# A change to a kernel

A Trainium2 kernel in Tile. Each change is traced through the code before it is run; then its result is given, and at the end why.

## The inputs

From the reference program:

~~~python
kernel_name = 'mk_adj_preln_d4_adj_256_4adb9f'
~~~

The reference program's inputs, by name, type and shape:

~~~text
x: float32 [128, 64, 256]
adj: float32 [64, 64]
L0_gnn_W1: float32 [512, 256]
L0_gnn_b1: float32 [512]
L0_gnn_g1: float32 [512]
L0_gnn_be1: float32 [512]
L0_gnn_W2: float32 [256, 512]
L0_gnn_b2: float32 [256]
L0_gnn_g2: float32 [256]
L0_gnn_be2: float32 [256]
L1_gnn_W1: float32 [256, 128]
L1_gnn_b1: float32 [128]
L1_gnn_W2: float32 [128, 256]
L1_gnn_b2: float32 [256]
L2_gnn_Wg0: float32 [256, 256]
L2_gnn_bg0: float32 [256]
L2_gnn_Wg1: float32 [256, 256]
L2_gnn_bg1: float32 [256]
L2_gnn_Wih: float32 [4, 1024, 256]
L2_gnn_Whh: float32 [4, 1024, 256]
L2_gnn_bih: float32 [4, 1024]
L2_gnn_bhh: float32 [4, 1024]
L3_gnn_W_lin: float32 [256, 256]
L3_gnn_W_val: float32 [256, 256]
L3_gnn_a: float32 [4, 64]
L3_gnn_W_out: float32 [256, 256]
L3_gnn_src: int32 [512]
L3_gnn_dst: int32 [512]
~~~

## The kernel

This version passes the check below. Parts that the changes do not touch are left out, as marked.

~~~python
from contextlib import ExitStack
import concourse.bass as bass
import concourse.tile as tile
from concourse import mybir
from concourse.masks import make_identity
from concourse._compat import with_exitstack
F32 = mybir.dt.float32
I32 = mybir.dt.int32
AF = mybir.ActivationFunctionType
ALU = mybir.AluOpType
AX = mybir.AxisListType
PSUM = bass.MemoryType.PSUM
# ... lines 13 to 18 left out
class Ops:
# ... lines 20 to 22 left out
    def tt(self, o, a, b, op):
        self.v.tensor_tensor(o, a, b, op=op)
    def add(self, o, a, b):
        self.tt(o, a, b, ALU.add)
    def sub(self, o, a, b):
        self.tt(o, a, b, ALU.subtract)
    def mul(self, o, a, b):
        self.tt(o, a, b, ALU.mult)
    def ts(self, o, a, s1, op0, s2=None, op1=None):
        if op1 is None:
            self.v.tensor_scalar(o, a, s1, None, op0=op0)
        else:
            self.v.tensor_scalar(o, a, s1, s2, op0=op0, op1=op1)
    def stt(self, o, a, s, b, op0, op1, acc=None):
        if acc is None:
            self.v.scalar_tensor_tensor(o, a, s, b, op0=op0, op1=op1)
        else:
            self.v.scalar_tensor_tensor(o, a, s, b, op0=op0, op1=op1, accum_out=acc)
# ... lines 41 to 46 left out
    def copy(self, o, a):
        self.v.tensor_copy(o, a)
    def recip(self, o, a):
        self.v.reciprocal(o, a)
def halve(sq):
    return dict(s1=0.0, op0=ALU.is_ge, s2=0.5, op1=ALU.subtract)
class Eig:
# ... lines 54 to 57 left out
        self.ps = ctx.enter_context(tc.tile_pool(name="eigps", bufs=2, space=PSUM))
        self.tiles = {}
    def t(self, name, *shape, dt=F32):
        key = (name, shape)
        if key not in self.tiles:
            n = "e_" + name + "_" + "_".join(map(str, shape))
            self.tiles[key] = self.pool.tile([64, *shape], dt, name=n)
        return self.tiles[key]
    def psum(self, n):
        return self.ps.tile([64, n], F32, name="eps")
# ... lines 68 to 96 left out
        self.J = t("J", 64)
        nc.gpsimd.iota(self.J[:], pattern=[[1, 64]], base=0, channel_multiplier=0,
                       allow_small_or_imprecise_dtypes=True)
        self.P = t("P", 1)
# ... lines 101 to 114 left out
        self.R = t("R", 1)
# ... lines 116 to 127 left out
    def tridiagonal(self, S):
        o, nc, t = self.o, self.nc, self.t
        ident = self.k.ident[:64, :64]
        AQ = t("AQ", 128)
        A, QT = AQ[:, 0:64], AQ[:, 64:128]
        o.copy(A, S)
        o.copy(QT, ident)
        E = t("E", 64)
# ... lines 136 to 138 left out
        ssq, h, q, b, nz, den, kap, uc, pu, hk, nwc, nuc, nku = (
            t("h_" + x, 1) for x in "ssq h q b nz den kap uc pu hk nwc nuc nku".split())
        nc.vector.memset(u[:], 0.0)
        for i in range(62):
# ... lines 143 to 146 left out
            rest = u[:, i + 2:64]
# ... lines 148 to 162 left out
            R = self.mm(uc[:].to_broadcast([64, 64]), AQ[:])
# ... lines 164 to 177 left out
        D = t("D", 64)
        self.row_of(D[:], dc[:])
        return D, E, QT
    def split(self, D, E):
# ... lines 182 to 250 left out
        NB, kq, bq = t("NB", 4), t("kq", 4), t("bq", 4)
# ... lines 252 to 313 left out
    def sweep(self):
        o, nc, t = self.o, self.nc, self.t
        L = self.leaf
# ... lines 317 to 400 left out
        C, S = s16("C"), s16("S")
# ... lines 402 to 405 left out
        sm1, df2, tb, tb2, q2, rt1, rt2, cs, k, qt, cond, rn, c1, sn, swap = (
            s1("b_" + s) for s in "sm df tb tb2 q rt1 rt2 cs k qt cond rn c1 sn swap".split())
# ... lines 408 to 413 left out
        o.ts(q2[:], sm1[:], **halve(0))
# ... lines 415 to 422 left out
        o.ts(q[:], df2[:], **halve(0))
        o.stt(cs[:], q[:], rt, df2[:], ALU.mult, ALU.add)
        o.ts(qt[:], tb[:], **halve(0))
        o.ts(x[:], cs[:], cs[:], ALU.mult)
        o.tt(cond[:], x[:], tb2[:], ALU.is_gt)
# ... lines 428 to 435 left out
        o.tt(swap[:], q2[:], q[:], ALU.is_equal)
# ... lines 437 to 442 left out
        o.cp(S[:], OM[:], sn[:].to_broadcast([64, 16]))
        o.cp(C[:], OM[:], c1[:].to_broadcast([64, 16]))
# ... lines 445 to 453 left out
        o.cp(d, OM[:], rt1[:].to_broadcast([64, 16]))
        o.cp(d[:, 1:16], OM[:, 0:15], rt2[:].to_broadcast([64, 15]))
# ... lines 456 to 458 left out
        o.cp(e, OL[:], x[:].to_broadcast([64, 16]))
# ... lines 460 to 469 left out
    def leaves(self, DE, n):
# ... lines 471 to 474 left out
        left, li = t("left", 1), t("lefti", 1, dt=I32)
        o.ts(left[:], self.leaf["l"][:], 64.0, ALU.is_lt)
        p = self.mm(self.ones[:], left[:])
# ... lines 478 to 488 left out
        o.ts(oh[:], self.J[:, 0:16], self.R[:], ALU.is_equal)
# ... lines 490 to 497 left out
    def merge(self, QT, lam, w, rho, N):
        o, nc, t = self.o, self.nc, self.t
        ident = self.k.ident[:64, :64]
        J = self.J
# ... lines 502 to 504 left out
        DR, lt, eq, P = s64("DR"), s64("lt"), s64("eq"), s64("P")
        self.row_of(DR[:], lam[:])
        o.ts(lt[:], DR[:], lam[:], ALU.is_lt)
        o.stt(eq[:], DR[:], lam[:], self.below[:], ALU.is_equal, ALU.mult)
# ... lines 509 to 513 left out
        o.ts(P[:], J[:], rank[:], ALU.is_equal)
        X = t("X", N, 4)
        for f, lhsT in ((0, QT[:]), (1, lam[:].to_broadcast([64, 64]))):
# ... lines 517 to 526 left out
        o.copy(X[:, :, 3], J[:, 0:N])
        az, NS, RM, DEF = (t("m_" + x, N) for x in "az NS RM DEF".split())
# ... lines 529 to 533 left out
        o.tt(tol[:], tol[:], x[:], ALU.max)
        o.ts(tol[:], tol[:], 8.0 * EPS, ALU.mult)
        o.ts(az[:], az[:], rho, ALU.mult)
        o.ts(NS[:], az[:], tol[:], ALU.is_gt)
# ... lines 538 to 540 left out
        CUR, NP, NN = t("CUR", 4), t("NP", 3), t("NN", 3)
        h, dt, tz, rot, u, c, s, c2, s2, a = (s1("d_" + x) for x in "h dt tz rot u c s c2 s2 a".split())
        MK = t("m_MK", N)
        nc.vector.memset(CUR[:], 0.0)
        nc.vector.memset(NP[:], 0.0)
        o.cp(CUR[:], NS[:, 0:1].to_broadcast([64, 4]), X[:, 0, :])
        for j in range(1, N):
            qc, dc, zc = (CUR[:, i:i + 1] for i in range(3))
            qn, dn, zn = (X[:, j, i:i + 1] for i in range(3))
            o.ts(h[:], zc, zc, ALU.mult, TINY, ALU.max)
            o.stt(h[:], zn, zn, h[:], ALU.mult, ALU.add)
            o.sub(dt[:], dn, dc)
            o.stt(tz[:], zn, zc, dt[:], ALU.mult, ALU.mult)
# ... lines 554 to 559 left out
            o.ts(s[:], zc, u[:], ALU.mult, 2.0, ALU.mult)
            o.ts(a[:], qn, s[:], ALU.mult)
            o.stt(NP[:, 0:1], qc, c[:], a[:], ALU.mult, ALU.subtract)
# ... lines 563 to 571 left out
            o.cp(X[:, j, 0:3], rot[:].to_broadcast([64, 3]), NN[:])
            o.ts(MK[:], J[:, 0:N], CUR[:, 3:4], ALU.is_equal, rot[:], ALU.mult)
            o.cp(X[:, :, 0:3], MK[:, :, None].to_broadcast([64, N, 3]), NP[:, None, :].to_broadcast([64, N, 3]))
            o.tt(DEF[:], DEF[:], MK[:], ALU.max)
            o.cp(CUR[:], NS[:, j:j + 1].to_broadcast([64, 4]), X[:, j, :])
        wide, R3 = t("m_wide", 3, 64), t("m_R3", 3, 64)
        self.widen(wide[:, 0, :], X[:, :, 1], N)
        self.widen(wide[:, 1, :], X[:, :, 2], N)
        self.widen(wide[:, 2, :], DEF[:], N)
        p = self.mm(self.FIRST[N][:].to_broadcast([64, 64]), wide[:].rearrange("p a b -> p (a b)"))
# ... lines 582 to 597 left out
        dn, last, gap, hi, rz, f, right, sg, org = (s1("s_" + x) for x in "dn last gap hi rz f right sg org".split())
# ... lines 599 to 601 left out
        o.ts(last[:], dn[:], FAR / 2, ALU.is_gt)
# ... lines 603 to 608 left out
        def secular(out, delta, at):
            o.ts(xx[:], delta, at, ALU.subtract)
# ... lines 611 to 613 left out
        o.ts(de[:], Dm[:], dcol[:], ALU.subtract)
# ... lines 615 to 617 left out
        o.stt(right[:], f[:], 0.0, nl[:], ALU.is_lt, ALU.mult)
        o.ts(sg[:], right[:], -2.0, ALU.mult, 1.0, ALU.add)
        o.copy(org[:], dcol[:])
        o.cp(org[:], right[:], dn[:])
        o.ts(de[:], Dm[:], org[:], ALU.subtract)
# ... lines 623 to 625 left out
        for b in range(30, -1, -1):
# ... lines 627 to 629 left out
            o.mul(st[:], st[:], sg[:])
            secular(f[:], de[:], st[:])
            o.ts(f[:], f[:], sg[:], ALU.mult, 0.0, ALU.is_lt)
# ... lines 633 to 635 left out
        o.mul(st[:], st[:], sg[:])
        o.ts(de[:], de[:], st[:], ALU.subtract)
# ... lines 638 to 641 left out
        num, off, V = s64("num"), s64("off"), s64("V")
# ... lines 643 to 645 left out
        o.ts(off[:], off[:], 0.0, ALU.is_gt)
        nc.vector.memset(xx[:], 1.0)
        o.ts(rr[:], D, dcol[:], ALU.subtract, -1.0, ALU.mult)
# ... lines 649 to 659 left out
        o.ts(x[:], zcol[:], **halve(0))
# ... lines 661 to 676 left out
    def vectors(self, S, U, UT):
        o, t = self.o, self.t
        D, E, QhT = self.tridiagonal(S)
        DE, n, PT, WS, rho = self.split(D, E)
        QT, lam = self.leaves(DE, n)
        self.merge(QT, lam, WS[:, 0:1], rho[:, 0:1], 32)
        QsT, V = self.merge(QT, lam, WS[:, 1:2], rho[:, 1:2], 64)
# ... lines 684 to 689 left out
R = 65
# ... lines 691 to 723 left out
class Plan:
# ... lines 725 to 768 left out
    def rest(self):
# ... lines 770 to 777 left out
class Fast:
    def __init__(self, tc, ctx, k):
        self.tc, self.nc, self.k = tc, k.nc, k
        self.o = Ops(k.nc)
        self.pool = ctx.enter_context(tc.tile_pool(name="fast", bufs=1))
        self.rows = ctx.enter_context(tc.tile_pool(name="fastr", bufs=2))
        self.ps = ctx.enter_context(tc.tile_pool(name="fastps", bufs=2, space=PSUM))
        self.psv = ctx.enter_context(tc.tile_pool(name="fastvps", bufs=1, space=PSUM))
        self.tiles = {}
    def t(self, name, p, *shape, dt=F32):
        if name not in self.tiles:
            self.tiles[name] = self.pool.tile([p, *shape], dt, name="f_" + name)
        return self.tiles[name]
    def mm(self, *terms, p=64, n=64):
        ps = self.ps.tile([p, n], F32, name="fps")
# ... lines 793 to 795 left out
    def act(self, out, a, f, **kw):
        return self.nc.scalar.activation(out, a, f, **kw)
    def sum(self, out, a, s, b, op0, op1=ALU.mult, name="junk"):
        n, w = a.shape[0], a.shape[-1]
        self.o.stt(self.t(name, 128, 64)[:n, 0:w], a, s, b, op0, op1, acc=out)
    def constants(self):
        o, nc, k, t = self.o, self.nc, self.k, self.t
        iota = lambda x, pat, base, m: nc.gpsimd.iota(x, pattern=pat, base=base, channel_multiplier=m,
                                                      allow_small_or_imprecise_dtypes=True)
        ident = k.ident
        self.J = t("J", 128, 64)
        iota(self.J[:], [[1, 64]], 0, 0)
# ... lines 808 to 816 stand in the diff
        self.JR = t("JR", 64, 64)
        o.copy(self.JR[:], ident[:64, 63::-1])
        self.I2 = t("I2", 64, 128)
        o.copy(self.I2[:, 0:64], ident[:64, :64])
        o.copy(self.I2[:, 64:128], ident[:64, :64])
        self.q, self.uw, self.ME = t("q", 128, 18, 4, 2), t("uw", 128, 4, 2), t("ME", 128, 2, 64)
        for x, v in ((self.q[:, 0, :, 0], 0.0), (self.q[:, 0, :, 1], 1.0), (self.q[:, 1, :, 0], 1.0),
# ... lines 824 to 832 left out
        o.ts(self.low[:], self.J[:64, :], self.P, ALU.is_lt)
# ... lines 834 to 842 left out
        iota(X[0:64, :], [[1, 64]], 1, 64)
        iota(X[64:128, :], [[1, 64]], 1, 64)
        o.ts(X[:], X[:], self.dl, ALU.mult, -2.0, ALU.add)
        self.HN = t("HN", 128, 64)
        o.ts(self.HN[:], self.J[:], -0.5, ALU.add, self.h, ALU.mult)
    def tridiagonal(self, S, made, plan):
        o, nc, t = self.o, self.nc, self.t
# ... lines 850 to 942 stand in the diff
        ident = self.k.ident[:64, :64]
        V, VT = t("V", 64, 64), t("VT", 64, 64)
        p = self.ps.tile([64, 64], F32, name="fps")
        nc.tensor.transpose(p[:], V[:], ident)
        self.act(VT[:], p[:], AF.Copy)
        kc = t("kc", 64, 1)
        self.sum(kc[:], self.KAPs, 1.0, ident, ALU.mult)
        N, NT, B = t("N0", 64, 64), t("NT0", 64, 64), t("B0", 64, 64)
        o.stt(N[:], self.mm((VT[:], VT[:]))[:], kc[:], self.low[:], ALU.mult, ALU.mult)
        p = self.ps.tile([64, 64], F32, name="fps")
        nc.tensor.transpose(p[:], N[:], ident)
        self.act(NT[:], p[:], AF.Copy)
        self.act(B[:], V[:], AF.Copy, scale=kc[:])
        for k in range(6):
            p = self.mm((NT[:], B[:]))
            B2 = t(f"B{(k + 1) % 3}", 64, 64)
            o.tt(B2[:], B[:], p[:], ALU.add if k else ALU.subtract)
            B = B2
            if k < 5:
                N2, NT2 = t(f"N{(k + 1) % 3}", 64, 64), t(f"NT{(k + 1) % 3}", 64, 64)
                self.act(N2[:], self.mm((NT[:], N[:]))[:], AF.Copy)
                self.act(NT2[:], self.mm((N[:], NT[:]))[:], AF.Copy)
                N, NT = N2, NT2
        self.GT = t("GT", 64, 64)
# ... lines 967 to 977 stand in the diff
        o.copy(NE[:], NB[:])
        o.ts(NE[:, 0:1], pe[:, 0:1], -1.0, ALU.mult)
        pd = self.mm((self.k.ones[:64, 0:64], DM[:]))
        D = t("D", 64, 64)
        o.copy(D[:], pd[:])
        ae, rr, ex = t("ae", 64, 64), t("rr", 64, 64), t("ex", 64, 64)
        o.mabs(ae[:], NE[:])
        o.copy(rr[:], ae[:])
        o.add(rr[:, 1:64], ae[:, 1:64], ae[:, 0:63])
        lo, hi, w, sc, mid = (t("c_" + s, 64, 1) for s in "lo hi w sc mid".split())
        o.sub(ex[:], D[:], rr[:])
        o.red(lo[:], ex[:], ALU.min)
        o.add(ex[:], D[:], rr[:])
        o.red(hi[:], ex[:], ALU.max)
# ... lines 992 to 997 left out
        o.mabs(ex[:], D[:])
        o.tt(ex[:], ex[:], ae[:], ALU.max)
        o.red(nrm[:], ex[:], ALU.max)
        o.mul(nrm[:], nrm[:], sc[:])
        Q = t("Q", 64, 2, 64)
        o.ts(Q[:, 0, :], D[:], mid[:], ALU.subtract, sc[:], ALU.mult)
# ... lines 1004 to 1013 left out
    def poly(self, X, each):
        o, nc, t = self.o, self.nc, self.t
        PB = t("PB", 128, 33, 64)
        W = t("W", 128, 64)
        o.ts(PB[:, 1, :], X, self.DD[:, 0:1], ALU.subtract)
        for s in range(1, 32):
            o.stt(W[:], X, self.DD[:, s:s + 1], PB[:, s, :], ALU.subtract, ALU.mult)
# ... lines 1021 to 1028 left out
    def values(self):
# ... lines 1030 to 1033 left out
        def signs(s):
            if s % 4 == 3:
                SG = self.SG = self.rows.tile([128, 4, 64], F32, name="f_SG", bufs=3)
# ... lines 1037 to 1041 left out
        sg = t("tws", 64, 3, 64)
        for i, y in enumerate((det[:], PB[0:64, 32, :], pb[:, 0:64])):
            self.act(sg[:, i, :], y, AF.Sign)
        o.mul(sg[:, 0, :], sg[:, 0, :], sg[:, 1, :])
        o.mul(sg[:, 0, :], sg[:, 0, :], sg[:, 2, :])
        for last, y in enumerate((sg[:, 0, :], self.SG[0:64, 3, :])):
# ... lines 1048 to 1053 left out
        o.stt(OH[:], self.TR[:], NN[:, 0:1], CM[:], ALU.is_lt, ALU.subtract)
        p = self.ps.tile([64, 65], F32, name="fps")
        nc.tensor.matmul(p[:, 0:64], OH[:], NN[:, 0:64], start=True, stop=True)
        nc.tensor.matmul(p[:, 64:65], CM[:], NN[:, 64:65], start=True, stop=True)
        c, L = t("v_c", 64, 1), t("v_L", 64, 1)
        self.sum(c[:], p[:, 0:64], self.TC[:], self.one[:], ALU.is_gt)
        o.add(c[:], c[:], p[:, 64:65])
        o.ts(L[:], c[:], self.dl, ALU.mult, -2.0, ALU.add)
        X1 = self.X0
        p = self.mm((self.I2[:], L[:]), p=128, n=1)
# ... lines 1064 to 1067 left out
        cf, c1, f0, f1, lam = (t("v_" + x, 64, 1) for x in "cf c1 f0 f1 lam".split())
        self.cf = cf
        self.sum(cf[:], F[:], 0.0, self.one[:], ALU.is_gt)
        o.ts(c1[:], cf[:], -1.0, ALU.add)
        J = self.J[:64, :]
        self.sum(f1[:], J, cf[:], F[:], ALU.is_equal, name="jk")
        self.sum(f0[:], J, c1[:], F[:], ALU.is_equal)
# ... lines 1075 to 1078 left out
        o.add(lam[:], L[:], c1[:])
        o.ts(lam[:], lam[:], -2.0, ALU.max, 2.0, ALU.min)
        self.lam = lam
    def twisted(self):
        o, nc, t = self.o, self.nc, self.t
        J = self.J[:64, :]
        nl = t("nl", 128, 1)
        o.copy(nl[:], self.mm((self.I2[:], self.lam[:]), p=128, n=1)[:])
        ME, M = self.ME, self.ME[:, 0, :]
        o.ts(M, self.DD[:], nl[:], ALU.subtract)
        q, qt = self.q, t("qt", 128, 2, 4, 2)
        rows = ME[:].rearrange("p t (c s) -> p t c s", c=4)
        for s in range(16):
            o.mul(qt[:], rows[:, :, :, s, None].to_broadcast([128, 2, 4, 2]), q[:, s + 1::-1, :, :][:, 0:2])
# ... lines 1093 to 1095 left out
        for c in (1, 2):
            o.mul(ut[:], q[:, 17:15:-1, c, :], uw[:, c, None, :].to_broadcast([128, 2, 2]))
# ... lines 1098 to 1102 left out
        o.mul(pt, q[:, 1:17].rearrange("p s c v -> p c v s"), uw[:, :, :, None].to_broadcast([128, 4, 2, 16]))
# ... lines 1104 to 1108 left out
        DR = t("DR", 128, 2, 64)
        D, R = DR[:, 0, :], DR[:, 1, :]
        o.mul(D, pc[:, 1:65], pr)
        o.mul(R[:, 0:63], pc[:, 0:63], pr[:, 1:64])
        pb = self.mm((self.k.ident[64:128, 64:128], DR[64:128].rearrange("p a b -> p (a b)")), n=128)
        g, RF, RB, OHr, z1, z = (t("w_" + x, 64, 64) for x in "g RF RB OH z1 z".split())
        gm, r, nn = (t("w_" + x, 64, 1) for x in "gm r nn".split())
        self.gm, self.nn = gm, nn
        o.sub(g[:], D[0:64, :], M[0:64])
        o.mul(RF[:], R[0:64, :], self.NE[:])
# ... lines 1119 to 1123 left out
        o.ts(OHr[:], g[:], gm[:], ALU.is_gt, 64.0, ALU.mult)
        o.add(OHr[:], OHr[:], J)
        o.red(r[:], OHr[:], ALU.min)
        o.ts(OHr[:], J, r[:], ALU.is_equal)
        o.stt(RF[:], J, r[:], RF[:], ALU.is_lt, ALU.mult)
        o.stt(RB[:], J, r[:], RB[:], ALU.is_gt, ALU.mult)
# ... lines 1130 to 1132 left out
        self.sum(nn[:], z[:], 1.0, z[:], ALU.mult)
        y, ri, inv = (t("w_" + x, 64, 1) for x in "y ri inv".split())
# ... lines 1135 to 1141 left out
        sx, sy, s, s2, hf, x = (t("g_" + n, 64, 1) for n in "sx sy s s2 hf x".split())
# ... lines 1143 to 1153 left out
        aa, a2, cand, clear, agree, use, sgn, z2, g1 = (
            t("g_" + n, 64, 1) for n in "aa a2 cand clear agree use sgn z2 g1".split())
# ... lines 1156 to 1163 left out
        zs = self.zs = t("w_zs", 64, 64)
        o.ts(zs[:], zn[:], sgn[:], ALU.mult)
# ... lines 1166 to 1172 left out
        o.tt(clear[:], x[:], x2[:], ALU.is_le)
        o.mul(clear[:], clear[:], z2[:])
        o.mul(x[:], s[:], s2[:])
        o.stt(agree[:], x[:], 0.0, clear[:], ALU.is_gt, ALU.max)
# ... lines 1177 to 1179 left out
        o.tt(self.signed[:], g1[:], agree[:], ALU.max)
    def verdict(self, U):
        o, nc, t = self.o, self.nc, self.t
        ok, c, x, y = (t("k_" + n, 64, 1) for n in "ok c x y".split())
        row, r2 = t("ex", 64, 64), t("rr", 64, 64)
# ... lines 1185 to 1194 left out
        o.tt(c[:], y[:], x[:], ALU.is_le)
        good(c[:])
        p = self.mm((self.lam[:].to_broadcast([64, 64]), self.k.ident[:64, :64]))
        o.copy(row[:], p[:])
        o.sub(r2[:, 0:63], row[:, 1:64], row[:, 0:63])
        o.red(x[:], r2[:, 0:63], ALU.min)
        o.ts(y[:], self.nrm[:], 3e-4, ALU.mult)
        o.tt(c[:], x[:], y[:], ALU.is_ge)
        good(c[:])
        o.mabs(r2[:, 0:63], self.NE[:, 0:63])
        o.red(x[:], r2[:, 0:63], ALU.min)
# ... lines 1206 to 1215 stand in the diff
        p = self.mm((U, U))
        o.sub(row[:], p[:], self.k.ident[:64, :64])
        o.mul(row[:], row[:], row[:])
        o.red(x[:], row[:], ALU.max)
        o.ts(c[:], x[:], 2e-5 ** 2, ALU.is_le)
        good(c[:])
        bad, li = t("k_bad", 64, 1), t("k_badi", 64, 1, dt=I32)
        o.ts(bad[:], ok[:], 1.0, ALU.not_equal)
# ... lines 1224 to 1226 left out
    def vectors(self, U, UT):
        o, nc, t = self.o, self.nc, self.t
        self.scale()
# ... lines 1230 to 1234 left out
        p = self.ps.tile([64, 64], F32, name="fps")
        nc.tensor.transpose(p[:], self.zs[:], self.k.ident[:64, :64])
        self.act(ZT[:], p[:], AF.Copy)
        o.copy(U, self.mm((self.GT[:], ZT[:]))[:])
        self.act(UT, self.mm((ZT[:], self.GT[:]))[:], AF.Copy)
        return self.verdict(U)
B, N, D = 128, 64, 256
P = 128
NB = 16
TPB = 4
BT = 512
E = 512
# ... lines 1247 to 1256 left out
class Kernel:
    def __init__(self, tc, ctx, io):
        self.tc, self.nc, self.ctx, self.io = tc, Engines(tc), ctx, io
        self.o = Ops(self.nc)
        self.const = ctx.enter_context(tc.tile_pool(name="const", bufs=1))
# ... lines 1262 to 1266 left out
    def act(self, out, a, f, **kw):
        self.nc.scalar.activation(out, a, f, **kw)
    def act_copy(self, out, a):
        self.act(out, a, AF.Copy)
    def move(self, out, a):
# ... lines 1272 to 1274 left out
        else:
            self.act(out, a, AF.Copy)
# ... lines 1277 to 1279 left out
    def begin(self):
        nc, o, io = self.nc, self.o, self.io
        self.ident = self.c("ident", P, P)
# ... lines 1283 to 1285 left out
        self.A, self.AT = self.c("A", N, N), self.c("AT", N, N)
# ... lines 1287 to 1289 left out
        for i in range(NB):
# ... lines 1291 to 1300 left out
    def adjacency(self, fast, plan):
# ... lines 1302 to 1307 left out
        self.S = self.c("S", N, N)
# ... lines 1309 to 1315 left out
        dd, An, Ah, L = t("dd", 2, N), t("An", N), t("Ah", N), t("L", N)
        V = lambda emit, *needs, busy=0.09, ready=0.22: plan.chain("V", emit, needs, busy, ready)
        now = {}
        def keep(name, a, b, p=64):
            now[name] = fast.mm((a, b), p=p)
        came = plan.chain("T", lambda: None, (), 0.0, 3.0)
# ... lines 1322 to 1328 left out
        q = plan.chain("S", lambda: self.act(y[:], dm[:], AF.Sqrt), [d], 0.13, 0.25)
        l = V(lambda: o.add(L[:], self.A[:], self.AT[:]), came)
        l = V(lambda: o.ts(L[:], L[:], -0.5, ALU.mult), l)
        l = V(lambda: o.stt(L[:], I, deg[:, 0:1], L[:], ALU.mult, ALU.add), l, deg0, ready=0.3)
        z = V(lambda: o.ts(pos[:], deg[:, 0:1], 0.0, ALU.is_gt), deg0)
# ... lines 1334 to 1339 left out
        d = V(lambda: o.ts(dd[:, 0, :], I, di[:, 0:1], ALU.mult), d, busy=0.15, ready=0.28)
        d = plan.chain("T", lambda: keep("s", L[:], dd[:, 0, :]), [d, l], 0.3, 0.5)
        made = V(lambda: o.ts(self.S[:], now["s"][:], di[:, 0:1], ALU.mult), d, busy=0.15, ready=0.28)
        V = lambda emit, *needs: plan.beside("V", emit, needs, 0.15, 0.3)
        a = V(lambda: o.add(An[:], self.A[:], I), came)
        d = V(lambda: o.ts(dd[:, 1, :], I, di[:, 1:2], ALU.mult), h)
        def hat():
            now["h"] = fast.psv.tile([P, N], F32, name="fvps")
            self.mm(now["h"][:N, :], An[:], dd[:, 1, :])
# ... lines 1349 to 1351 left out
        d = plan.beside("T", hat, [a, d], 0.3, 0.5)
        d = V(lambda: o.ts(Ah[:], now["h"][:N, :], di[:, 1:2], ALU.mult), d)
        d = plan.beside("T", both, [d], 0.3, 0.5)
        d = V(lambda: o.copy(self.BDH[0:64, 0:64], now["b"][0:64, :]), d)
        return made, V(lambda: o.copy(self.BDH[64:128, 64:128], now["b"][64:128, :]), d)
    def eigenvectors(self):
        nc = self.nc
        self.U, self.UT = self.c("U", N, N), self.c("UT", N, N)
# ... lines 1360 to 1366 stand in the diff
            fast.tridiagonal(self.S[:], made, plan)
            nc.ordered = True
            plan.emit()
            nc.ordered = False
            left = fast.vectors(self.U[:], self.UT[:])
            for bd, M in ((self.BDA, self.AT), (self.BDU, self.U), (self.BDUT, self.UT)):
                self.block_diagonal(bd, M[:], fast.psv, "fvps")
            plan.rest()
            plan.emit()
# ... lines 1376 to 1378 left out
            bad = nc.values_load(left[0:1, 0:1], min_val=0, max_val=64)
        with self.tc.If(bad < 1, preferred_fallthrough_block=False, label="holds") as holds:
            pass
        with holds.Else():
            with ExitStack() as ex:
                eig = Eig(self.tc, ex, self)
                eig.constants()
                eig.vectors(self.S[:], self.U[:], self.UT[:])
            with ExitStack() as cx:
                psum = cx.enter_context(self.tc.tile_pool(name="adjps", bufs=2, space=PSUM))
                self.block_diagonal(self.BDU, self.U[:], psum)
                self.block_diagonal(self.BDUT, self.UT[:], psum)
    def stage(self, pools, waits="pool"):
        cx = ExitStack()
        got = []
        for name, bufs in pools:
            kw = dict(space=PSUM) if name.endswith("ps") else {}
            got.append(cx.enter_context(self.tc.tile_pool(name=name, bufs=bufs, reuse_waits=waits, **kw)))
# ... lines 1397 to 1419 left out
    def norm(self, pool, i, h=None, by=None):
# ... lines 1421 to 1423 left out
        for j in range(TPB):
            self.act(h[:, j, :], self.X[i][:, j, :], AF.Relu, scale=r[:, j:j + 1], bias=m[:, j:j + 1])
# ... lines 1426 to 1451 left out
            p = psum.tile([P, BT], F32, name="ps")
# ... lines 1453 to 1500 left out
    def open0(self, ctx):
# ... lines 1502 to 1506 left out
        for i in range(1, NB):
            self.load_x(i)
        self.W0 = W1, self.weights(w, "w0_2", io["L0_gnn_W2_t"])
        self.v0 = [self.columns(w, "w0_" + n, io["L0_gnn_" + n]) for n in "b1 g1 be1 b2 g2 be2".split()]
        self.st1 = w.tile([P, 4, NB, 6], F32, name="st1")
        self.sums = w.tile([P, 2, 2, NB], F32, name="sums")
# ... lines 1513 to 1516 left out
    def hidden0(self, plan, mixes):
        pool, used, banks = self.p0, {}, []
        for lo, hi in ((0, 1), (1, 4), (4, 8), (8, 12), (12, 16)):
            r, m, steps = self.norms(pool, range(lo, hi))
            came = [plan.event(4.5 + 1.5 * (i + (i > 0))) for i in range(lo, min(hi, 4))]
            d, first = [], (hi - lo) * TPB
            for n, (engine, emit) in enumerate(steps):
                if n < first:
                    d.append(plan.beside(engine, emit, [came[n // TPB]] if came else [], 0.36, 0.45, urgent=not lo))
                else:
                    d = [plan.beside(engine, emit, d, 0.12, 0.25, urgent=not lo)]
            for i in range(lo, hi):
                banks += self.hidden_block(i, r[:, i - lo], m[:, i - lo], plan, d + used.get(i - 3, []) + [mixes], used)
        self.features0(plan, banks, used)
    def hidden_block(self, i, r, m, plan, needs, used):
        nc, pool, psum, W1 = self.nc, self.p0, self.ps0, self.W0[0]
        beside, now = plan.beside, {}
        def relu(j):
            if j == 0:
                now["z"] = pool.tile([P, 4, BT], F32, name="z", bufs=3)
                now["h"] = now["z"][:, 0:2, :].rearrange("p c (t d) -> p (c t) d", d=D)
            self.act(now["h"][:, j, :], self.X[i][:, j, :], AF.Relu, scale=r[:, j:j + 1], bias=m[:, j:j + 1])
# ... lines 1539 to 1543 left out
        def product(hc, k, kc):
            if k == kc == 0:
                now["p", hc] = psum.tile([P, BT], F32, name="ps")
            s = slice(D * k, D * k + D)
            self.mm(now["p", hc][:, s], W1[:, kc, hc * P:(hc + 1) * P], now["z"][:, 2 + kc, s], kc == 0, kc == 1)
        h = [beside("S", lambda j=j: relu(j), needs, 0.52, 0.6) for j in range(TPB)]
        mixed = []
        for dc in range(2):
            bank = []
            x = beside("T", lambda dc=dc: mix(dc, 0), h, 0.5, 0.6, bank)
            x = beside("T", lambda dc=dc: mix(dc, 1), [x], 0.5, 0.66)
            x = beside("S", lambda dc=dc: self.act(now["z"][:, 2 + dc, :], now["m", dc][:], AF.Copy), [x], 0.55, 0.65)
# ... lines 1556 to 1558 left out
        for hc in range(4):
            bank = []
            x = beside("T", lambda hc=hc: product(hc, 0, 0), mixed, 0.43, 0.43, bank)
            for k, kc in ((0, 1), (1, 0), (1, 1)):
                x = beside("T", lambda hc=hc, k=k, kc=kc: product(hc, k, kc), [x], 0.43, 0.6 if k and kc else 0.43)
            used[i].append(x)
            bank.append(beside("V", lambda hc=hc: nc.vector.bn_stats(self.st1[:, hc, i, :], now["p", hc][:]), [x],
                               0.62, 0.7, urgent=i >= NB - 2))
            bank.append(beside("S", lambda hc=hc: self.act(self.hidden(i, hc), now["p", hc][:], AF.Copy),
# ... lines 1568 to 1570 left out
    def features0(self, plan, made, used):
        nc, o, pool, psum, W2 = self.nc, self.o, self.p0, self.ps0, self.W0[1]
        b1, g1, be1, b2, g2, be2 = self.v0
        beside, w = plan.beside, self.w0
# ... lines 1575 to 1588 left out
        for i in range(NB):
            now = {}
            def relu(hc, i=i, now=now):
                if hc == 0:
                    now["z"] = pool.tile([P, 4, BT], F32, name="z", bufs=3)
                self.act(now["z"][:, hc, :], self.hidden(i, hc), AF.Relu, scale=sc1[:, hc:hc + 1],
# ... lines 1595 to 1601 left out
            def product(oc, k, kc, i=i, now=now):
                if ("p", oc) not in now:
                    now["p", oc] = psum.tile([P, BT], F32, name="ps")
                s = slice(D * k, D * k + D)
                self.mm(now["p", oc][:, s], W2[:, kc, oc * P:(oc + 1) * P], now["z"][:, kc, s], kc == 0, kc == 3)
            def out(oc, i=i, now=now):
                self.act(self.part(i, oc), now["p", oc][:], AF.Copy, accum_out=s1[:, oc, i:i + 1])
            def square(oc, i=i, now=now):
                self.act(now["p", oc][:], now["p", oc][:], AF.Square, bias=less[:, oc:oc + 1],
                         accum_out=s2[:, oc, i:i + 1])
# ... lines 1612 to 1614 left out
            for oc in range(2):
                bank, x = [], None
                if i == 0 and oc == 0:
                    for n in range(14):
                        x = beside("T", busy, [x] if n else used[15], 0.49, 0.49, None if n else bank)
                for k in range(2):
                    for kc in range(4):
                        x = beside("T", lambda oc=oc, k=k, kc=kc, f=product: f(oc, k, kc), [z[kc]] + ([x] if x else []),
# ... lines 1623 to 1634 left out
                else:
                    x = beside("S", lambda oc=oc, f=square: f(oc), [e] + shifted, 0.65, 0.8)
# ... lines 1637 to 1642 left out
        sequence([("V", lambda: o.red(mean, s1, ALU.add)),
                  ("V", lambda: o.red(var, s2, ALU.add)),
                  ("V", lambda: o.ts(mean, mean, 1.0 / (NB * BT), ALU.mult)),
                  ("V", lambda: o.add(q, mean, less[:])),
                  ("V", lambda: o.mul(q, q, q)),
                  ("V", lambda: o.stt(var, var, 1.0 / (NB * BT), q, ALU.mult, ALU.subtract)),
# ... lines 1649 to 1654 left out
    def features1(self, i):
        sc2, sh2 = self.affine2
        for oc in range(2):
            self.act(self.part(i, oc), self.part(i, oc), AF.Identity, scale=sc2[:, oc:oc + 1], bias=sh2[:, oc:oc + 1])
    def layers12(self):
        nc, o, io = self.nc, self.o, self.io
        cx, (w, pool, psum, ps2, ps0) = self.stage([("l1w", 1), ("l1", 2), ("l1ps", 4), ("l1bps", 2), ("l1eps", 2)])
        with cx:
            tables = self.mixes2(w, psum)
            self.w3 = self.ctx.enter_context(self.tc.tile_pool(name="l3w", bufs=1, side="right"))
            first, *rest = self.layer2(pool, psum, ps2, ps0)
            self.layer1(pool, psum, ps2, ps0, tables, first)
            for step in rest:
# ... lines 1668 to 1673 left out
    def layer1(self, pool, psum, ps2, ps0, tables, after):
# ... lines 1675 to 1678 left out
        p = psum.tile([P, BT], F32, name="ps")
# ... lines 1680 to 1685 left out
            p = psum.tile([P, BT], F32, name="ps")
# ... lines 1687 to 1691 left out
        def second(i):
            g = gs.pop(i)
            y = ys[i] = pool.tile([P, 2, 2, D], F32, name="y")
            for k in range(2):
# ... lines 1696 to 1698 left out
                o.add(y[:, k, :, :], p[:], b2[:, None, :].to_broadcast([P, 2, D]))
        def back(i):
            y = ys.pop(i)
            ps = [psum.tile([P, 2, D], F32, name="ps") for r in range(2)]
# ... lines 1703 to 1716 left out
        p = psum.tile([P, BT], F32, name="ps")
# ... lines 1718 to 1725 left out
        for i in range(NB + 1):
            if i < NB:
# ... lines 1728 to 1732 left out
            if i + 1 < NB:
                mixed(i + 1)
            if i < NB:
# ... lines 1736 to 1738 left out
            if i + 3 < NB:
                self.end0(i + 3, ps0)
            if i + 2 < NB:
# ... lines 1742 to 1745 left out
            if i == NB - 1:
# ... lines 1747 to 1759 left out
            p = psum.tile([P, BT], F32, name="ps")
# ... lines 1761 to 1763 left out
            p = psum.tile([P, BT], F32, name="ps")
# ... lines 1765 to 1768 left out
            p = psum.tile([P, BT], F32, name="ps")
# ... lines 1770 to 1804 left out
                p = psum.tile([P, BT], F32, name="ps")
# ... lines 1806 to 1824 left out
        cx, (w, wq, gp, tp, zp, psum, pst) = self.stage([("lsw", 1), ("lswq", 1), ("lsg", 2), ("lst", 2), ("lsz", 2),
                                                         ("lsps", 7), ("lstps", 1)], "tile")
# ... lines 1827 to 1897 left out
    def lstm(self, p, t, ch, Ws):
        o = self.o
        gp, tp, zp, psum, bias = self.lp
        w0, w1, H = ch["w0"], ch["w1"], self.nodes(ch["q"])
        nw = w1 - w0
        W = nw * 16
# ... lines 1904 to 1906 left out
        T = tp.tile([P, 4, 256], F32, name="ls_tx")[:, :, 0:W].rearrange("p n (w b) -> p n w b", b=16)
# ... lines 1908 to 1920 left out
        def gates(xs, fs):
# ... lines 1922 to 1924 left out
                    ps = psum.tile([P, BT], F32, name="ps")
# ... lines 1926 to 1935 left out
            def product(m, bank, first):
                if first:
                    banks[bank] = psum.tile([P, 2, 256], F32, name="ps")
                for i, x in enumerate(xs):
                    for j, (A, Bm) in enumerate(parts):
                        out = banks[bank][:, i, 0:W]
                        if len(Bm[m].shape) == 3:
                            out = out.rearrange("p (w b) -> p w b", b=16)
                        self.nc.tensor.matmul(out, A[m][:, x, :], Bm[m], start=first and i == 0 and j == 0,
                                              stop=i == n - 1 and j == len(parts) - 1, skip_group_check=True)
                return banks[bank][:, 0:n, 0:W]
# ... lines 1947 to 1949 left out
            U = self.u_.next().rearrange("p (x w) -> p x w", x=2)[:, 0:n, 0:W]
# ... lines 1951 to 1984 left out
    def edges(self, w, pool, psum):
# ... lines 1986 to 1993 left out
        row, col = pool.tile([P, E], F32, name="ed_row"), pool.tile([P, 2, 4], F32, name="ed_col")
        o.copy(row[:], ri)
        o.copy(col[:], ci[:])
        J, C = pool.tile([P, E], F32, name="ed_J"), pool.tile([P, 4], F32, name="ed_C")
# ... lines 1998 to 2010 left out
        ps = [psum.tile([P, E], F32, name="pe") for x in range(2)]
# ... lines 2012 to 2056 left out
    def layer3(self):
        nc, o, io = self.nc, self.o, self.io
        cx, (w,) = self.stage([("l3x", 1)], "tile")
        with cx:
            cy, pools = self.stage([("l3", 2), ("l3v", 2), ("l3s", 1), ("l3r", 6), ("l3ps", 5), ("l3cps", 1), ("l3yps", 1)], "tile")
            with cy:
# ... lines 2063 to 2067 left out
                WQV = w.tile([P, 2, 2 * D], F32, name="w3_qv")
# ... lines 2069 to 2074 left out
                WQV = self.sums3(w, WQV)
                self.queries(st, 0, WQV, *pools)()
                for g in range(8 * NG):
# ... lines 2078 to 2091 left out
                    if ahead:
                        rest = self.queries(st, ahead, WQV, *pools)
# ... lines 2094 to 2096 left out
                        p = pools[4].tile([P, BT], F32, name="ps")
# ... lines 2098 to 2111 left out
            p = psum.tile([P, BT], F32, name="ps")
# ... lines 2113 to 2115 left out
        A = [[hT[:, k, 256 * t:256 * t + 256] for k in range(2)] for t in range(2)]
        S = sp.tile([P, 2, 256], F32, name="hS")
# ... lines 2118 to 2131 left out
    def queries(self, st, i, WQV, pool, vp, sp, rp, psum, psc, psy):
        nc, o, (A, S1, S2, S3) = self.nc, self.o, st["sums", i]
        Q = st["Q", i] = rp.tile([P, TPB, D], F32, name="Q", bufs=1)
        V = st["V", i] = rp.tile([P, TPB, D], F32, name="XV", bufs=7)
        banks = {}
        def product(a, m, bank, first):
            if first:
                banks[bank] = psum.tile([P, 2, D], F32, name="ps")
            for u in range(2):
                nc.tensor.matmul(banks[bank][:, u, :], a[:, u * P:(u + 1) * P], WQV[m], start=first and u == 0,
                                 stop=u == 1, skip_group_check=True)
            return banks[bank][:]
        Z, U = V[:, 0:2, :], V[:, 2:4, :]
# ... lines 2145 to 2150 left out
        def rest():
# ... lines 2152 to 2176 left out
                p = psum.tile([P, E], F32, name="ps")
# ... lines 2178 to 2191 left out
    def turn(self, st, WO, pools):
# ... lines 2193 to 2195 left out
        W = [self.spread(st, v, c, *pools) for c in (0, 2)]
# ... lines 2197 to 2201 left out
        p = psum.tile([P, 4, P], F32, name="ps")
# ... lines 2203 to 2206 left out
        W = [self.spread(st, v + 1, 0, *pools)]
        p = psum.tile([P, P], F32, name="ps")
# ... lines 2209 to 2216 left out
        p = psum.tile([P, 4, P], F32, name="ps")
# ... lines 2218 to 2225 left out
        W = [self.spread(st, v + 2, 0, *pools)]
        self.weighted(st, v, *pools)
        late = lambda: None
        for v in range(8 * NG - 8, 8 * NG + 2):
# ... lines 2230 to 2234 left out
            if v + 1 < 8 * NG:
                W = [self.spread(st, v + 1, 0, *pools)]
# ... lines 2237 to 2266 left out
        p = psum.tile([P, 4, P], F32, name="ps")
# ... lines 2268 to 2276 left out
    def spread(self, st, g, c, pool, vp, sp, rp, psum, psc, psy):
        at, i = st["at", g // 8], g % 8
        W = []
# ... lines 2280 to 2286 left out
        A = psum.tile([P, 2, HEADS, N], F32, name="ps")
# ... lines 2288 to 2294 left out
    def weighted(self, st, g, pool, vp, sp, rp, psum, psc, psy):
        a, V = st["a", g], st["V", g // 2]
        yp = psy.tile([P, 2, E], F32, name="y2")
# ... lines 2298 to 2312 left out
            p = psum.tile([P, 2, D], F32, name="ps")[:, 0:hi - lo, :]
# ... lines 2314 to 2317 left out
        def add():
            for p, lo, hi in parts:
                x = self.X[g // 2][:, 2 * (g % 2) + lo:2 * (g % 2) + hi, :]
                self.o.add(x, x, p)
                self.nc.sync.dma_start(out[(2 * g + lo) * P:(2 * g + hi) * P, :].rearrange("(t p) d -> p t d", p=P), x)
# ... lines 2323 to 2369 left out
~~~

## The check

Each version is built for the chip and then run in the instruction-level simulator with its race detector on. The run must end, and the outputs must be finite and agree with the reference within bounds. A version can fail by a data race, a semaphore race, a deadlock, NaN or inf, wrong values, a read of memory that it has not written, or a refusal by the build. The simulator fills memory that was never written with NaN and refuses most reads of bytes that still belong to an earlier tile. Tile gives a tile its slot at its first write; tiles of one tag take their slots in the order in which the code first writes them, while other ready work may be reordered; a deadlock over slots is found when the kernel is built.

## Change 1, to the kernel above

~~~diff
--- before.py
+++ after.py
@@ -808,9 +808,8 @@
         self.P128 = t("P", 128, 1)
         iota(self.P128[:], [[0, 1]], 0, 1)
         self.P = self.P128[:64]
-        self.MK, self.E0 = t("MK", R, 64), t("E0", R, 1)
-        o.ts(self.MK[:], self.J[:R, :], self.P128[:R], ALU.is_gt)
-        o.ts(self.E0[:], self.P128[:R], 0.0, ALU.is_equal)
+        self.MK = t("MK", 64, 64)
+        o.ts(self.MK[:], self.J[:64, :], self.P, ALU.is_gt)
         self.TR, self.TC = t("TR", 64, 64), t("TC", 64, 1)
         iota(self.TR[:], [[-1, 64]], 63, 0)
         iota(self.TC[:], [[0, 1]], 63, -1)
@@ -850,93 +849,106 @@
         ident = self.k.ident
         A = self.A = t("A", R, 64)
         m = t("SR", 64, 64)
-        OA, TT, KAP, V = t("OA", R, 64, 2), t("TT", R, 64), t("KAP", R, 64), t("V", 64, 64)
-        for x in (A, KAP, V):
+        NB, OA, KAP, V = t("NB", 64, 64), t("OA", 64, 64, 2), t("KAP", 64, 64), t("V", 64, 64)
+        nc.vector.memset(OA[:], 1.0)
+        for x in (A, NB, KAP, V):
             nc.vector.memset(x[:], 0.0)
-        self.x0, self.v = ([t(f"{n}{i}", R, 66) for i in range(2)] for n in ("x0", "v"))
-        for x in (*self.x0, *self.v):
+        self.left, self.right = ([t(f"{n}{i}", R, 66) for i in range(2)] for n in ("L", "R"))
+        self.ex = [t(f"EX{i}", R, 2, 64) for i in range(2)]
+        for x in (*self.left, *self.right, *self.ex):
             nc.gpsimd.memset(x[:], 0.0)
-        self.ja = t("ja", R, 64)
-        self.s0, self.r, self.dd, self.xc = (t("h_" + x, R, 1) for x in "s0 r d xc".split())
+        for c in (63, 62):
+            self.unit(c)
+        self.ja = t("ja", 64, 64)
+        self.s0, self.r, self.dd, self.sg, self.qh, self.qs = (t("h_" + x, 64, 1) for x in "s0 r d q qh qs".split())
         now = {}
         go = plan.chain
         def keep(name, a, b):
             now[name] = self.mm((a, b))
         def row():
-            now["p"] = self.ps.tile([R, 64], F32, name="fps")
-            nc.tensor.matmul(now["p"][:], self.wide(ident[0:R, 63:64]), A[:], start=True, stop=True)
+            now["p"] = self.ps.tile([P, 64], F32, name="fps")[:R]
+            nc.tensor.matmul(now["p"], ident[0:R, 63:64].to_broadcast([R, R]), A[:], start=True, stop=True)
         d = go("T", lambda: keep("p", S, self.JR[:]), [made], 0.3, 0.5)
         d = go("V", lambda: o.copy(m[:], now["p"][:]), [d], 0.15, 0.28)
         d = go("T", lambda: keep("p", self.JR[:], m[:]), [d], 0.3, 0.5)
         rest = go("V", lambda: o.copy(A[0:64], now["p"][:]), [d], 0.15, 0.28)
         d = go("T", row, [rest], 0.3, 0.5)
+        rest = go("V", lambda: o.mul(self.ex[1][0:64, 1, :], A[0:64, 63:64].to_broadcast([64, 64]),
+                                        self.MK[:, 63:64].to_broadcast([64, 64])), [rest], 0.09, 0.25)
         def first():
-            x = now["x"] = self.rows.tile([R, 65], F32, name="f_x", bufs=6)
-            o.copy(x[:, 0:63], now["p"][:, 0:63])
+            x = now["x", 63] = self.rows.tile([64, 65], F32, name="f_x", bufs=6)
+            o.copy(x[:, 0:63], now["p"][0:64, 0:63])
         row = go("V", first, [d], 0.15, 0.28)
-        h = go("S", lambda: self.square(now, 63), [row], 0.34, 0.42)
+        h = go("S", lambda: self.square(now["x", 63], 63), [row], 0.34, 0.42)
         for c in range(63, 1, -1):
             row, h, rest = self.householder(c, now, go, row, h, rest)
-    def wide(self, column):
-        return column.to_broadcast([R, R])
-    def square(self, now, w):
-        x = now["x"]
+    def unit(self, c):
+        self.nc.gpsimd.tensor_copy(self.ex[c % 2][0:64, 0, :], self.k.ident[0:64, c - 1:c].to_broadcast([64, 64]))
+    def square(self, x, w):
         self.act(self.ja[:, 0:w], x[:, 0:w], AF.Square, accum_out=x[:, w:w + 1])
     def householder(self, c, now, go, row, h, rest):
         o, nc, t = self.o, self.nc, self.t
-        ident, A = self.k.ident, self.A
-        OA, TT, KAP, V = t("OA", R, 64, 2), t("TT", R, 64), t("KAP", R, 64), t("V", 64, 64)
-        s0, r, dd, xc, x0, v = self.s0, self.r, self.dd, self.xc, self.x0[c % 2], self.v[c % 2]
-        x = lambda a, b: now["x"][:, a:b]
-        q, tt, kap = OA[:, c, 0:1], TT[:, c:c + 1], KAP[:, c:c + 1]
+        A, ex = self.A, self.ex
+        NB, OA, KAP, V = t("NB", 64, 64), t("OA", 64, 64, 2), t("KAP", 64, 64), t("V", 64, 64)
+        s0, r, dd, q, qh, qs, left, right = (self.s0, self.r, self.dd, self.sg, self.qh, self.qs,
+                                             self.left[c % 2], self.right[c % 2])
+        x = lambda a, b: now["x", c][:, a:b]
+        nx = lambda a, b: now["x", w][:, a:b]
+        nb, kap = NB[:, c - 1:c], KAP[:, c:c + 1]
         e, w = 0.001 * c, c - 1
-        def product(name, column):
-            now[name] = self.ps.tile([R, 64], F32, name="fps")
-            nc.tensor.matmul(now[name][:, 0:c], self.wide(column), A[:, 0:c], start=True, stop=True)
-        def copied(name, scale):
-            now[name] = self.rows.tile([R, 64], F32, name="f_" + name)
-            self.act(now[name][:, 0:c], now["zp"][:, 0:c], AF.Copy, scale=scale)
+        def products():
+            zy = now["zy"] = self.ps.tile([P, 64], F32, name="fps")
+            nc.tensor.matmul(zy[:, 0:c], ex[c % 2][:].rearrange("p a b -> p (a b)"), A[:, 0:c], start=True, stop=True)
+        def row_z():
+            now["z"] = self.rows.tile([64, 64], F32, name="f_z", bufs=1)
+            self.act(now["z"][:, 0:c], now["zy"][0:64, 0:c], AF.Copy)
         def row_uA():
-            now["uA"] = self.rows.tile([R, 64], F32, name="f_uA")
-            o.stt(now["uA"][:, 0:c], now["zq"][:, 0:c], tt, now["yp"][:, 0:c], ALU.mult, ALU.add)
+            now["uA"] = self.rows.tile([64, 64], F32, name="f_uA", bufs=1)
+            o.stt(now["uA"][:, 0:c], now["z"][:, 0:c], nb, now["zy"][64:128, 0:c], ALU.mult, ALU.add)
         def row_uk():
-            nc.sync.dma_start(V[c:c + 1, 0:c], now["x"][0:1, 0:c])
-            now["uk"] = self.rows.tile([R, 64], F32, name="f_uk")
+            nc.sync.dma_start(V[c:c + 1, 0:c], now["x", c][0:1, 0:c])
+            now["uk"] = self.rows.tile([64, 64], F32, name="f_uk", bufs=1)
             self.act(now["uk"][:, 0:c], x(0, c), AF.Copy, scale=kap)
+        def side(out, a, scale):
+            nc.gpsimd.tensor_scalar(out, a[0:1, 0:c], scale, None, op0=ALU.mult)
         def outer():
-            p = now["p"] = self.ps.tile([R, 64], F32, name="fps")
-            nc.tensor.matmul(p[:, 0:c], x0[:, 0:R], v[:, 0:c], start=True, stop=False)
-            nc.tensor.matmul(p[:, 0:c], v[:, 0:R], x0[:, 0:c], start=False, stop=True)
-        def row_x():
-            now["x"] = self.rows.tile([R, 65], F32, name="f_x", bufs=6)
-            o.stt(x(0, w), now["uk"][:, 0:w], v[:, w:c], now["z"][:, 0:w], ALU.mult, ALU.add)
+            p = now["p"] = self.ps.tile([P, 64], F32, name="fps")[:R]
+            nc.tensor.matmul(p[:, 0:c], left[:, 0:R], right[:, 0:c], start=True, stop=True)
+        def row_x1():
+            now["x", w] = self.rows.tile([64, 65], F32, name="f_x", bufs=6)
+            o.stt(nx(0, w), now["uk"][:, 0:w], now["uA"][:, w:c], now["z"][:, 0:w], ALU.mult, ALU.subtract)
+        zy = go("T", products, [rest], 0.25, 0.45)
         sq = go("S", lambda: self.act(s0[:], x(c, c + 1), AF.Sqrt), [h], 0.13, 0.25)
-        sg = go("V", lambda: o.ts(q, x(c - 1, c), **halve(0)), [row], 0.09, 0.25)
-        m = go("V", lambda: o.mul(xc[:], A[:, c:c + 1], self.MK[:, c:c + 1]), [rest], 0.09, 0.25)
-        z = go("T", lambda: product("zp", ident[0:R, c - 1:c]), [rest], 0.13, 0.38)
-        y = go("T", lambda: product("yp", xc[:]), [m], 0.13, 0.38)
-        oa = go("S", lambda: self.act(OA[:, c, 1:2], x(c - 1, c), AF.Copy, scale=q), [row, sg], 0.13, 0.25)
-        zs = go("S", lambda: copied("zq", q), [z, sg], 0.15, 0.27 + e)
+        oa = go("S", lambda: self.act(OA[:, c, 1:2], x(c - 1, c), AF.Copy), [row], 0.13, 0.25)
+        sg = go("V", lambda: o.ts(q[:], x(c - 1, c), **halve(0)), [row], 0.09, 0.25)
+        g = go("V", lambda: o.mul(qh[:], q[:], x(c, c + 1)), [sg, h], 0.09, 0.25)
         d = go("V", lambda: o.recip(r[:], s0[:]), [sq], 0.09, 0.25)
-        d = go("V", lambda: o.stt(tt, r[:], x(c, c + 1), s0[:], ALU.mult, ALU.add), [d, h], 0.09, 0.25)
-        zc = go("S", lambda: copied("z", 1.0), [z], 0.15, 0.27 + e)
-        uA = go("V", row_uA, [d, zs, y], 0.12 + e, 0.25 + e)
-        d = go("V", lambda: o.stt(x(c - 1, c + 1), OA[:, c, :], tt, x(c - 1, c + 1), ALU.mult, ALU.add), [d, oa],
+        qr = go("S", lambda: self.act(qs[:], s0[:], AF.Copy, scale=q[:]), [sq, sg], 0.13, 0.25)
+        zs = go("S", row_z, [zy], 0.14, 0.27 + e)
+        b = go("V", lambda: o.stt(nb, r[:], qh[:], qs[:], ALU.mult, ALU.add), [d, g, qr], 0.09, 0.25)
+        d = go("V", lambda: o.stt(x(c - 1, c + 1), OA[:, c, :], nb, x(c - 1, c + 1), ALU.mult, ALU.add), [b, oa],
                0.09, 0.25)
-        u = go("S", lambda: self.act(x0[:, 0:c], x(0, c), AF.Copy, scale=self.E0[:]), [d], 0.16, 0.3 + e)
+        uA = go("V", row_uA, [b, zy, zs], 0.12 + e, 0.25 + e)
         k = go("V", lambda: o.recip(kap, x(c, c + 1)), [d], 0.09, 0.25)
         uk = go("S", row_uk, [k], 0.16, 0.32 + e)
-        d = go("V", lambda: self.sum(dd[:], now["uA"][:, 0:c], 0.5, x(0, c), ALU.mult), [uA, d], 0.2 + e, 0.28 + e)
-        d = go("V", lambda: o.stt(v[:, 0:c], now["uk"][:, 0:c], dd[:], now["uA"][:, 0:c], ALU.mult, ALU.subtract),
-               [d, uk], 0.15 + e, 0.26 + e)
-        p = go("T", outer, [d, u], 0.25, 0.47)
+        sides = [go("P", lambda: side(left[64:65, 0:c], now["uA"], -1.0), [uA], 0.15, 0.4)]
+        sides += [go("P", lambda: side(out, now["x", c], KAP[0:1, c:c + 1]), [k], 0.15, 0.4)
+                  for out in (left[0:1, 0:c], right[64:65, 0:c])]
+        d = go("V", lambda: self.sum(dd[:], now["uA"][:, 0:c], kap, x(0, c), ALU.mult), [uA, k], 0.2 + e, 0.28 + e)
+        v = go("V", lambda: o.stt(right[0:64, 0:c], x(0, c), dd[:], now["uA"][:, 0:c], ALU.mult, ALU.subtract),
+               [d], 0.12 + e, 0.26 + e)
         if c > 2:
-            row = go("V", row_x, [d, zc], 0.15 + e, 0.22 + e)
-            row = go("V", lambda: o.stt(x(0, w), v[:, 0:w], now["uk"][:, w:c], x(0, w), ALU.mult, ALU.add),
-                     [row], 0.15 + e, 0.25 + e)
-            h = go("S", lambda: self.square(now, w), [row], 0.28 + e, 0.36 + e)
-        rest = go("V", lambda: o.stt(A[0:c, 0:c], now["p"][0:c, 0:c], KAP[0:c, c:c + 1], A[0:c, 0:c], ALU.mult, ALU.add),
-                  [p, k], 0.12 + e, 0.22 + e)
+            row = go("V", row_x1, [uk], 0.12 + e, 0.26 + e)
+        p = go("T", outer, [v] + sides, 0.25, 0.45)
+        if c > 2:
+            row = go("V", lambda: o.stt(nx(0, w), right[0:64, 0:w], now["uk"][:, w:c], nx(0, w), ALU.mult, ALU.subtract),
+                     [row, v], 0.12 + e, 0.25 + e)
+            h = go("S", lambda: self.square(now["x", w], w), [row], 0.28 + e, 0.36 + e)
+            m = go("V", lambda: o.stt(ex[w % 2][0:64, 1, :], now["p"][0:64, w:c].to_broadcast([64, 64]), A[0:64, w:c],
+                                         self.MK[:, w:c].to_broadcast([64, 64]), ALU.add, ALU.mult), [p], 0.12, 0.25)
+        rest = go("V", lambda: o.add(A[0:c, 0:c], A[0:c, 0:c], now["p"][0:c, 0:c]), [p], 0.12 + e, 0.22 + e)
+        if c > 3:
+            go("P", lambda: self.unit(c - 2), [zy], 0.15, 0.4)
         return row, h, rest
     def reflectors(self):
         o, nc, t = self.o, self.nc, self.t
@@ -967,11 +979,8 @@
         o.sub(self.GT[:, ::-1], ident, self.mm((B[:], V[:]))[:])
     def scale(self):
         o, nc, t = self.o, self.nc, self.t
-        NB, A = t("SR", 64, 64), self.A[:64, :]
-        OA, TT = t("OA", R, 64, 2)[:64], t("TT", R, 64)[:64, :]
-        self.KAPs = t("KAP", R, 64)[:64, :]
-        nc.vector.memset(NB[:], 0.0)
-        o.mul(NB[:, 1:63], OA[:, 2:64, 0], TT[:, 2:64])
+        NB, A = t("NB", 64, 64), self.A[:64, :]
+        self.KAPs = t("KAP", 64, 64)[:]
         DM, NE = t("DM", 64, 64), t("NE", 64, 64)
         o.mul(DM[:], A, self.k.ident[:64, :64])
         pe = self.mm((self.k.ident[:64, 1:2].to_broadcast([64, 64]), A))
@@ -1206,10 +1215,10 @@
         o.ts(y[:], self.nrm[:], 1e-5, ALU.mult)
         o.tt(c[:], x[:], y[:], ALU.is_ge)
         good(c[:])
-        NB, OA = t("SR", 64, 64), t("OA", R, 64, 2)[:64]
+        NB, OA = t("NB", 64, 64), t("OA", 64, 64, 2)
         o.mul(r2[:, 0:62], NB[:, 1:63], NB[:, 1:63])
         o.ts(r2[:, 0:62], r2[:, 0:62], 1.0 - 2.0 ** -18, ALU.mult)
-        o.stt(row[:, 0:62], OA[:, 2:64, 1], 4.0, OA[:, 2:64, 1], ALU.mult, ALU.mult)
+        o.mul(row[:, 0:62], OA[:, 2:64, 1], OA[:, 2:64, 1])
         o.tt(r2[:, 0:62], row[:, 0:62], r2[:, 0:62], ALU.is_lt)
         o.red(c[:], r2[:, 0:62], ALU.min)
         good(c[:])
@@ -1360,7 +1369,7 @@
         with ExitStack() as ex:
             fast = Fast(self.tc, ex, self)
             fast.constants()
-            plan = Plan(dict(T=0.6, S=0.3, V=0.3), 5)
+            plan = Plan(dict(T=0.6, S=0.3, V=0.3, P=0.0), 5)
             made, mixes = self.adjacency(fast, plan)
             self.open0(ex)
             self.hidden0(plan, mixes)
~~~

### Trace

1. The diff, hunk by hunk.
 - `constants`: `MK` shrinks from [65,64] to [64,64] and `E0` goes.
 - `tridiagonal`: `TT`, `x0`, `v` and `xc` go. New are `NB` [64,64], `L0/L1` and `R0/R1` [65,66], `EX0/EX1` [65,2,64], and `q`, `qh`, `qs`. `OA` is filled with 1.0. The PSUM `fps` tiles become [128,64].
 - `householder`: one product gives z and y together. The outer product is a single matmul of `left` and `right`, with three Pool `side` copies, and Pool also does `unit`. `f_z`, `f_uA` and `f_uk` have `bufs=1`; `f_x` keeps 6.
 - `scale` and `verdict`: `NB` is read directly, and `OA[...,1]` loses the factor 4.
 - `eigenvectors`: the plan gains engine `P`.

2. Initial contents. `for x in (*self.left, *self.right, *self.ex): nc.gpsimd.memset(x[:], 0.0)` covers row 64 and every column. `unit(63)` and `unit(62)` follow it, filling `ex[1][0:64,0,:]` with identity column 62 and `ex[0]` with column 61. `ex[1][0:64,1,:]` is `A[:,63]` masked by `MK[:,63]` (rows p < 63). `A`, `NB`, `KAP` and `V` are zeroed on Vector. No unwritten read arises in the first trip.

3. Scalars at c=63. `square` puts the sum of squares h in x[63]. `q` is ±0.5, `qh = q*h`, `qs = q*s0`, and `nb = r*qh + qs = q(h/s0+s0)`, which is sign times the norm. With `OA[:,c,0]=1` and `OA[:,c,1]=x[62]`, the stt gives x[62]+nb and x[62]*nb+h. These are the last entry of u and half its squared norm, so `kap` is right. The old code held q*x in `OA[...,1]`, so 4*(q*x)^2 equals x^2, and the new check without the 4 agrees. Columns 1..62 of `NB` are written for c=2..63, as `scale` needs.

4. The joint product. lhsT is `ex[c % 2]` viewed as [65,128] and rhs is `A[:,0:c]` [65,c]. The output is [128,c] in one 2 KiB bank. Rows 0:64 hold row c-1 of A and rows 64:128 hold x'A. `row_uA` has one PSUM input, `zy[64:128]`, and SBUF `z`, so the rule of at most one PSUM tensor input on VectorE (the Trainium skill, PSUM) holds. uA = nb*z + x'A is correct.

5. Operands elsewhere. The next-column stt reads `now["p"][0:64, w:c]` broadcast from PSUM, an SBUF scalar, and broadcast `MK` from SBUF, again one PSUM input. `rest` adds SBUF `A` and PSUM `p`. The Pool instructions touch only SBUF: `left`, `right`, `uA`, `x`, `KAP`, `ex`, `ident`. `left[64:65]` and `right[64:65]` start at a quadrant boundary. Their inputs start at partition 0; the Trainium skill does not say that a one-row shift is refused on Pool.

6. Is `ex` reused safely? `unit(c-2)` writes `ex[c % 2][:,0]` after `zy` of c has read it; it is next read at c-2, a whole trip later. The column stt needs old `A` and is registered before `rest` on the same engine. Plan's body is left out, so its keeping of that order is not seen; nothing printed reverses it.

7. Slots. `f_z` of c is last read by `row_x1` and `f_uk` by the second row stt. `f_uA` is read by `side`, the dd sum, v and `row_x1`. All precede the next trip's write, which waits on `zy` after `rest`. `fps` alternates zy and p with two slots, each released by readers that need no later slot. No cycle is visible.

8. The outer product as intended: row 0 of `left` is kap*u, rows 1..63 zero, row 64 is -uA; row 0 of `right` is v = dd*u - uA, row 64 is kap*u. Then p = kap*u v' - kap*uA u', the correct rank-2 update. Stale columns at or beyond c affect only unused or masked rows.

9. Does row 0 of `left` really get written? The line is `sides += [go("P", lambda: side(out, now["x", c], KAP[0:1, c:c+1]), [k], 0.15, 0.4) for out in (left[0:1, 0:c], right[64:65, 0:c])]`. The lambda holds the comprehension variable `out` by reference. If `go` stores it, both calls run after the comprehension ends and see `right[64:65, 0:c]`.

10. Does `plan.chain` store its callables? `fast.tridiagonal(self.S[:], made, plan)` is followed by `nc.ordered = True` and `plan.emit()`. The chain gets engine, needs, busy and ready times, and fillers registered earlier by `hidden0` must interleave with it. Other deferred callables in loops bind explicitly: `lambda j=j: relu(j)`, `lambda hc=hc: ...`. So deferral is what the printed lines show, although the body is left out. In the same trip `left`, `right` and `c` are locals of one `householder` call and remain right; only `out` is wrong.

11. Consequence. `right[64:65]` is written twice with the same data on one engine, and `left[0:1]` keeps its memset zeros for all 62 trips. For c=63, p = -uA * kap u' alone: A becomes A - (Au) kap u', lacking the terms in v. The row path still uses the full formula, so row 62 held in `x` disagrees with column 62 built from p. In middle trips (c=32) A is nonsymmetric and z, the diagonal and uA are wrong; at c=2 the whole trailing block is. Nothing reads unwritten bytes, since the zeros were written.

12. Could the fallback hide it? `holds.Else()` recomputes when `verdict` counts failures. Printed tests look at eigenvalue gaps, sizes of `NE`, `OA` against `NB`, and orthogonality of `U`. Each reflector is built from its own x, nb and kap, so it stays orthogonal; `U` is then an orthonormal basis for the wrong tridiagonal matrix. No printed test compares `U` with `S`. Lines 1185 to 1194 are left out, and a gap test might trip by chance, so a rescue is possible. Growth to inf is also possible, because column and row disagree, but the first update alone is A times a reflector and keeps its size.

13. Forecast. The fault met first is the late-bound `out`: half of the symmetric update is lost in every trip, on every schedule. The likely result is finite but wrong eigenvectors in `U` and wrong outputs. The remaining ways out are the fallback firing (a pass) and blow-up.

Verdict before the run: it gives wrong values (chance of passing: 19 in 100).

### Result

The version produced NaN or inf.

~~~text
NonfiniteError: f_v_f1_2933 has 59 nonfinite elements, 92.1875%
~~~

## Trying a fix

Step 9 found it: the late-bound `out`. Row 0 of `left` stays zero, so `A` and the row `x` part. `f_v_f1_2933` is `f1`, with 59 of 64 nonfinite.

~~~diff
--- before.py
+++ after.py
@@ -933,5 +933,5 @@
         uk = go("S", row_uk, [k], 0.16, 0.32 + e)
         sides = [go("P", lambda: side(left[64:65, 0:c], now["uA"], -1.0), [uA], 0.15, 0.4)]
-        sides += [go("P", lambda: side(out, now["x", c], KAP[0:1, c:c + 1]), [k], 0.15, 0.4)
+        sides += [go("P", lambda out=out: side(out, now["x", c], KAP[0:1, c:c + 1]), [k], 0.15, 0.4)
                   for out in (left[0:1, 0:c], right[64:65, 0:c])]
         d = go("V", lambda: self.sum(dd[:], now["uA"][:, 0:c], kap, x(0, c), ALU.mult), [uA, k], 0.2 + e, 0.28 + e)
~~~

Binding `out` when the lambda is made sends one copy to `left[0:1]` and one to `right[64:65]`, so the matmul gives the full symmetric update and `A` agrees with the row path. No tile, slot or instruction is added. The write to `left[0:1]` brings a new dependence on the matmul two trips back, which Tile orders. A left-out reader of the removed names, or rounding near a bound, is the remaining risk. Chance of passing: 88 in 100.

The patched version passed the check.

The run confirms that the missing copy into `left[0:1, 0:c]` was the fault, and the patch cures it; nothing of the change is given up and no ordering beyond the restored write's own is added. How `f1` became nonfinite is left to the left-out lines, and the pass does not settle it. No other printed deferred lambda shows the slip; the patched version was not run on a chip.

## Why change 1 failed

The rule is Python's: a lambda looks up a comprehension variable when it is called, not when it is made, and here the plan calls it after the comprehension has ended. A default argument fixes the value at creation. Before the change no callable in `householder` captured a loop variable: `outer` used `x0` and `v`, locals of one call. The emitted program itself lacked the write, so a chip would have computed from the same wrong matrix (not run).

The trace in hindsight. Steps 9 to 11 found the fault correctly, and the patch bore out step 10's reading that the callables are deferred. The forecast went wrong in steps 12 and 13, which name blow-up as a way out but do not follow it into a consumer. No step visited `values` or `poly`, although `verdict` reads `self.lam`, which `values` sets, so the eigenvalue search precedes the tests that step 12 weighs. Step 12's claim that `U` is then an orthonormal basis presumes that this search stays finite, and in the run it did not.

There `poly` multiplies a long chain of `X - DD` factors, and `self.sum(f1[:], J, cf[:], F[:], ALU.is_equal, name="jk")` takes `f1` from `F`. Step 12's "the first update alone is A times a reflector and keeps its size" is true but covers only c=63. From c=62 on, `uA` mixes `nb*z` with a product of a column that differs from the row behind `nb`, so that size bound does not carry over to the remaining trips. The printed lines leave blow-up open in those trips, though they do not by themselves fix the magnitude.

To carry over. When a deferred callable is made inside a comprehension or a loop, check that the value of the loop variable is fixed when the callable is made, for instance by a default argument. When an update is lost from an iterative reduction, follow the damaged matrix through the next consumer for values that can become nonfinite before forecasting finite wrong values.
